# A change to a kernel

A Trainium2 kernel in Tile for eight cores. Each change is traced through the code before it is run; then its result is given, and at the end why.

## The inputs

From the reference program:

~~~python
kernel_name = 'mk_prb_d2_jaxref_r4_36f51a'
~~~

The reference program's inputs, by name, type and shape, before any split over the cores:

~~~text
L0_attn_x: bfloat16 [1, 2048, 512]
L0_attn_wq: bfloat16 [512, 512]
L0_attn_wk: bfloat16 [512, 128]
L0_attn_wv: bfloat16 [512, 128]
L0_attn_wo: bfloat16 [512, 512]
L0_ffn_W_up: bfloat16 [2048, 512]
L0_ffn_W_gate: bfloat16 [2048, 512]
L0_ffn_W_down: bfloat16 [512, 2048]
L1_attn_Wq: bfloat16 [512, 512]
L1_attn_bq: bfloat16 [512]
L1_attn_Wk: bfloat16 [512, 512]
L1_attn_bk: bfloat16 [512]
L1_attn_Wv: bfloat16 [512, 512]
L1_attn_bv: bfloat16 [512]
L1_attn_Wg: bfloat16 [512, 512]
L1_attn_bg: bfloat16 [512]
L1_ffn_Wa: bfloat16 [512, 1536]
L1_ffn_Wp: bfloat16 [512, 512]
L1_ffn_w_std: bfloat16 [16]
L1_ffn_w_rec: bfloat16 [16]
~~~

## The kernel

This version passes the check below.

~~~python
import math
import ml_dtypes
import numpy as np
import concourse.bass as bass
from concourse import mybir
from concourse.kernels.custom_comms.mesh import (
    tile_mesh_allgather_device,
    tile_mesh_alltoall_device,
    tile_mesh_reducescatter_device,
)
F32 = mybir.dt.float32
BF = mybir.dt.bfloat16
FH = mybir.dt.float16
ALU = mybir.AluOpType
ACT = mybir.ActivationFunctionType
AX = mybir.AxisListType
CORES = ("core_a", "core_b", "hbm")
GROUPS = [list(range(8))]
EPS = 1e-5
def input_shard_spec():
    return {
        "L0_attn_wq": (None, CORES),
        "L0_attn_wk": (None, CORES),
        "L0_attn_wv": (None, CORES),
        "L0_ffn_W_up": (CORES, None),
        "L0_ffn_W_gate": (CORES, None),
        "L0_ffn_W_down": (None, CORES),
        "L1_attn_Wq": (CORES, None),
        "L1_attn_Wk": (CORES, None),
        "L1_attn_Wv": (CORES, None),
        "L1_attn_Wg": (CORES, None),
        "L1_attn_bq": (CORES,),
        "L1_attn_bk": (CORES,),
        "L1_attn_bv": (CORES,),
        "L1_attn_bg": (CORES,),
        "L1_ffn_w_std": (CORES,),
        "L1_ffn_w_rec": (CORES,),
    }
def bc(ap, axis, n):
    a = ap.unsqueeze(axis)
    shape = list(a.shape)
    shape[axis] = n
    return a.to_broadcast(shape)
def kernel(tc, ins, outs):
    nc = tc.nc
    out = outs[0]
    x = ins["L0_attn_x"]
    V, S, P, T = nc.vector, nc.scalar, nc.gpsimd, nc.tensor
    eye = np.eye(128, dtype=np.float32)
    idx = np.arange(128)
    upper = (idx[:, None] <= idx[None, :]).astype(np.float32)
    freq = 10000.0 ** (-(np.arange(8, dtype=np.float32) * (2.0 / 16)))
    phase = np.arange(2048, dtype=np.float32)[:, None] * freq[None, :]
    low = np.concatenate([np.arange(64), np.arange(64)])
    mS, mT = np.where(upper.T > 0, 0.0, -1e30), np.where(upper > 0, 0.0, -1e30)
    c_bf = nc.inline_tensor(
        np.concatenate([eye[low], eye[low + 64], mS[low], mS[low + 64], mT[low], mT[low + 64], mS, mT,
                        np.ones((128, 128)), (idx[:, None] == 0) * np.ones((128, 128))], 1).astype(ml_dtypes.bfloat16), name="c_bf")
    c_id = nc.inline_tensor(eye.astype(ml_dtypes.bfloat16), name="c_id")
    c_fh = nc.inline_tensor(eye.astype(np.float16), name="c_fh")
    rope_t = np.stack([np.cos(phase), np.sin(phase)], 1).astype(np.float32)
    rope_t = rope_t.reshape(16, 128, 16).transpose(1, 0, 2).reshape(128, 256)
    c_f32 = nc.inline_tensor(
        np.ascontiguousarray(np.concatenate([upper, np.ones((128, 128)), eye, rope_t], 1).astype(np.float32)), name="c_f32")
    from contextlib import ExitStack
    with ExitStack() as es:
        pool = lambda name, bufs: es.enter_context(tc.tile_pool(name=name, bufs=bufs))
        cp = pool("const", 1)
        p1 = pool("work1", 1)
        p2 = pool("work2", 2)
        p4 = pool("work4", 4)
        pt_pool = pool("pt", 8)
        pst = es.enter_context(tc.psum_pool(name="pst", bufs=2))
        pmm = es.enter_context(tc.psum_pool(name="pmm", bufs=3))
        ppv = es.enter_context(tc.psum_pool(name="ppv", bufs=1))
        def mm():
            return pmm.tile([128, 512], F32, name="mm")
        def mmh(dt):
            return pmm.tile([128, 4, 128], dt, name="mm")
        cid = cp.tile([128, 128], BF, name="cid")
        cfh = cp.tile([128, 128], FH, name="cfh")
        cbf = cp.tile([128, 1280], BF, name="cbf")
        cf = cp.tile([128, 640], F32, name="cf")
        wqkv = cp.tile([128, 4, 96], BF, name="wqkv")
        S.dma_start(out=cid[:], in_=c_id[:, :])
        S.dma_start(out=wqkv[:, :, 0:64], in_=ins["L0_attn_wq"].rearrange("(k p) n -> p k n", p=128))
        S.dma_start(out=wqkv[:, :, 64:80], in_=ins["L0_attn_wk"].rearrange("(k p) n -> p k n", p=128))
        S.dma_start(out=wqkv[:, :, 80:96], in_=ins["L0_attn_wv"].rearrange("(k p) n -> p k n", p=128))
        xs = []
        for ch in range(4):
            t = p2.tile([128, 4, 512], BF, name="xs")
            xr = x[0, ch * 512:(ch + 1) * 512, :].rearrange("(t p) d -> p t d", p=128)
            if ch == 0:
                for h in range(2):
                    nc.sync.dma_start(out=t[:, 2 * h:2 * h + 2], in_=xr[:, 2 * h:2 * h + 2])
                S.dma_start(out=cf[:], in_=c_f32[:, :])
                S.dma_start(out=cfh[:], in_=c_fh[:, :])
                nc.sync.dma_start(out=cbf[:], in_=c_bf[:, :])
            else:
                nc.sync.dma_start(out=t[:], in_=xr)
            xs.append(t)
        idb = cid[:]
        h_e0, h_e1, h_s0, h_s1, h_t0, h_t1, maskS, maskST, onesb, e0 = (cbf[:, i * 128:(i + 1) * 128] for i in range(10))
        idh = cfh[:]
        tri, ones32, id32 = (cf[:, i * 128:(i + 1) * 128] for i in range(3))
        ropet = cf[:, 384:640].rearrange("p (t c f) -> p t c f", t=16, c=2)
        wraw = p1.tile([128, 3584], BF, name="pr1")
        wup = wraw[:, 0:1024].rearrange("p (a b) -> p a b", a=2)
        wgt = wraw[:, 1024:2048].rearrange("p (a b) -> p a b", a=2)
        wdn = wraw[:, 2048:3072].rearrange("p (a b) -> p a b", a=4)
        P.dma_start(out=wup, in_=ins["L0_ffn_W_up"].rearrange("(e p) d -> p e d", p=128))
        P.dma_start(out=wgt, in_=ins["L0_ffn_W_gate"].rearrange("(e p) d -> p e d", p=128))
        P.dma_start(out=wdn, in_=ins["L0_ffn_W_down"].rearrange("(k p) e -> p k e", p=128))
        pid = nc.sync.partition_id()
        pid4 = nc.sync.snap(pid % 4)
        xo = []
        for pc, off in enumerate((pid * 128, pid4 * 128 + 1024, pid4 * 128 + 1536)):
            t = cp.tile([128, 512], BF, name=f"xo{pc}")
            nc.sync.dma_start(out=t[:], in_=x[0, bass.ds(off, 128), :])
            xo.append(t)
        wo = cp.tile([128, 4, 512], BF, name="wo")
        nc.sync.dma_start(out=wo[:], in_=ins["L0_attn_wo"].rearrange("(k p) n -> p k n", p=128))
        wp = cp.tile([128, 4, 512], BF, name="wp")
        nc.sync.dma_start(out=wp[:], in_=ins["L1_ffn_Wp"].rearrange("(k p) n -> p k n", p=128))
        wl = [cp.tile([128, 512], BF, name=f"wl{i}") for i in range(2)]
        for i, nm in enumerate("qkvg"):
            nc.sync.dma_start(out=wl[i // 2][64 * (i % 2):64 * (i % 2) + 64, :], in_=ins["L1_attn_W" + nm][:, :])
        brow = cp.tile([128, 256], BF, name="brow")
        P.memset(brow[:], 0.0)
        for i, nm in enumerate("qkvg"):
            nc.sync.dma_start(out=brow[0:1, 64 * i:64 * i + 64], in_=ins["L1_attn_b" + nm][:].unsqueeze(0))
        wa = ins["L1_ffn_Wa"].rearrange("(k p) n -> p k n", p=128)
        was = cp.tile([128, 4, 192], BF, name="was")
        for o, w, base in ((0, 48, 0), (48, 48, 384), (96, 64, 768), (160, 16, 1280), (176, 16, 1408)):
            nc.sync.dma_start(out=was[:, :, o:o + w], in_=wa[:, :, bass.ds(pid * w + base, w)])
        wsr = cp.tile([128, 2, 2], BF, name="wsr")
        nc.sync.dma_start(out=wsr[:, 0, :], in_=ins["L1_ffn_w_std"][:].partition_broadcast(128))
        nc.sync.dma_start(out=wsr[:, 1, :], in_=ins["L1_ffn_w_rec"][:].partition_broadcast(128))
        zer = cp.tile([128, 512], FH, name="zer")
        P.memset(zer[:], 0.0)
        mhalf = cp.tile([128, 4], F32, name="mhalf")
        V.memset(mhalf[:], -0.5)
        half = cp.tile([128, 4], F32, name="half")
        V.memset(half[:], 0.5)
        cs_ps = mm()
        for k in range(4):
            T.matmul(cs_ps[:, 0:96], lhsT=onesb, rhs=wqkv[:, k, :], start=k == 0, stop=k == 3)
        csum = cp.tile([128, 96], F32, name="csum")
        V.tensor_copy(csum[:], cs_ps[:, 0:96])
        qT0 = [cp.tile([128, 2, 512], BF, name=f"qT_{c}") for c in range(4)]
        qT1 = [None] * 4
        kT0 = [cp.tile([128, 512], BF, name=f"kT0_{c}") for c in range(4)]
        v0 = [cp.tile([128, 4, 17], FH, name=f"v0_{c}") for c in range(4)]
        kT1 = [cp.tile([128, 2, 512], BF, name=f"kT1_{c}") for c in range(4)]
        v1 = [cp.tile([128, 4, 2, 33], FH, name=f"v1_{c}") for c in range(4)]
        xnT = {}
        qa0 = [cp.tile([128, 4, 4, 64], BF, name=f"qa0_{c}") for c in range(2)] * 2
        ka0 = [cp.tile([128, 4, 2, 64], BF, name=f"ka0_{c}") for c in range(2)] * 2
        qa1 = [cp.tile([128, 4, 2, 128], BF, name=f"qa1_{c}") for c in range(2)] * 2
        ka1 = [cp.tile([128, 4, 2, 128], BF, name=f"ka1_{c}") for c in range(2)] * 2
        for c in range(2):
            P.memset(qa0[c][:], 0.0)
            P.memset(ka0[c][:], 0.0)
            P.memset(ka0[c][:, :, :, 48:49], 1.0)
        for c in range(4):
            P.memset(v0[c][:, :, 16:17], 1.0)
        for c in range(2):
            P.memset(qa1[c][:], 0.0)
            P.memset(ka1[c][:], 0.0)
            P.memset(ka1[c][:, :, :, 96:97], 1.0)
        for c in range(4):
            P.memset(v1[c][:, :, :, 32:33], 1.0)
        def ln_stats(src, n):
            st = p2.tile([128, 4, 6], F32, name="bnst")
            mv = p2.tile([128, 4, 2], F32, name="bnmv")
            for t in range(n):
                V.bn_stats(out=st[:, t, :], in_=src[t])
                V.bn_aggr(out=mv[:, t, :], in_=st[:, t, :])
            ve = p2.tile([128, 4], F32, name="ve")
            V.tensor_scalar(ve[:, :n], mv[:, :n, 1], EPS, None, ALU.add)
            rs = p4.tile([128, 4], F32, name="rs")
            P.tensor_tensor(rs[:, :n], ve[:, :n], mhalf[:, :n], ALU.pow)
            nm = p4.tile([128, 4], F32, name="nm")
            V.tensor_scalar(nm[:, :n], mv[:, :n, 0], -1.0, None, ALU.mult)
            return rs, nm
        I32 = mybir.dt.int32
        kmax = {}
        def shift0(ch, rot, qa):
            sq = p1.tile([128, 4, 5, 16], F32, name="sq0")
            V.tensor_tensor(sq[:], rot[:].rearrange("p t (h d) -> p t h d", h=5), rot[:].rearrange("p t (h d) -> p t h d", h=5), ALU.mult)
            ns = p1.tile([128, 4, 5], F32, name="ns0")
            V.tensor_reduce(ns[:], sq[:], AX.X, ALU.add)
            km = p1.tile([128, 1], F32, name="km0")
            V.reduce_max(km[:], ns[:, :, 4], axis=AX.X)
            ps = mm()
            T.transpose(ps[0:1, 0:128], km[:], id32)
            kx = cp.tile([1, 1], F32, name=f"kx{ch}")
            V.reduce_max(kx[:], ps[0:1, 0:128], axis=AX.X)
            if ch:
                V.tensor_tensor(kx[:], kx[:], kmax[ch - 1][:], ALU.max)
            kmax[ch] = kx
            ps = mm()
            T.matmul(ps[:, 0:1], lhsT=ones32[0:1, :], rhs=kx[:], start=True, stop=True)
            kb = p1.tile([128, 1], F32, name="kb0")
            V.tensor_copy(kb[:], ps[:, 0:1])
            b2 = p1.tile([128, 4, 4], F32, name="b20")
            V.tensor_scalar(b2[:], ns[:, :, 0:4], kb[:, 0:1], None, ALU.mult)
            bi = p1.tile([128, 4, 4], I32, name="bi0")
            V.tensor_single_scalar(bi[:], b2[:].bitcast(I32), 1, ALU.logical_shift_right)
            bj = p1.tile([128, 4, 4], I32, name="bj0")
            V.tensor_scalar(bj[:], bi[:], float(0x1FBB4F2E), None, ALU.add)
            bb = bj[:].bitcast(F32)
            c1 = p1.tile([128, 4, 4], F32, name="c10")
            V.tensor_scalar(c1[:], bb, -1.04, 80.0, ALU.mult, ALU.add)
            V.scalar_tensor_tensor(qa[:, :, :, 48], bb, -0.4, c1[:], ALU.mult, ALU.min)
        def front0(ch):
            rs, nm = ln_stats([xs[ch][:, t, :] for t in range(4)], 4)
            xT = p1.tile([128, 4, 512], BF, name="xT")
            xnT[ch] = p2.tile([128, 4, 512], FH, name="xnT")
            for t in range(4):
                ps = mmh(BF)
                for k in range(4):
                    T.transpose(ps[:, k, :], xs[ch][:, t, k * 128:(k + 1) * 128], idb)
                nc.any.tensor_copy(xT[:, :, t * 128:(t + 1) * 128], ps[:])
            ps = mm()
            for t in range(4):
                for k in range(4):
                    T.matmul(ps[:, t * 96:(t + 1) * 96], lhsT=xT[:, k, t * 128:(t + 1) * 128], rhs=wqkv[:, k, :], start=k == 0, stop=k == 3)
            qkv = p1.tile([128, 4, 96], F32, name="qkv")
            for t in range(4):
                V.scalar_tensor_tensor(qkv[:, t, :], csum[:], nm[:, t:t + 1], ps[:, t * 96:(t + 1) * 96], ALU.mult, ALU.add)
            V.tensor_tensor(qkv[:], qkv[:], bc(rs[:], 2, 96), ALU.mult)
            cosr = bc(ropet[:, ch * 4:ch * 4 + 4, 0, :], 2, 5)
            sinr = bc(ropet[:, ch * 4:ch * 4 + 4, 1, :], 2, 5)
            qk = qkv[:, :, 0:80].rearrange("p t (h f c) -> p t h f c", h=5, c=2)
            a, b = qk[:, :, :, :, 0], qk[:, :, :, :, 1]
            rot = p1.tile([128, 4, 80], F32, name="rot")
            rv = rot[:].rearrange("p t (h f c) -> p t h f c", h=5, c=2)
            tm = p1.tile([128, 4, 4, 40], F32, name="ropetmp")
            tv = [tm[:, i].rearrange("p t (h f) -> p t h f", h=5) for i in range(4)]
            V.tensor_tensor(tv[0], a, cosr, ALU.mult)
            V.tensor_tensor(tv[1], b, sinr, ALU.mult)
            V.tensor_tensor(rv[:, :, :, :, 0], tv[0], tv[1], ALU.subtract)
            V.tensor_tensor(tv[2], a, sinr, ALU.mult)
            V.tensor_tensor(tv[3], b, cosr, ALU.mult)
            V.tensor_tensor(rv[:, :, :, :, 1], tv[2], tv[3], ALU.add)
            V.tensor_scalar(rot[:, :, 0:64], rot[:, :, 0:64], 0.25, None, ALU.mult)
            qa, ka = qa0[ch], ka0[ch]
            q4 = rot[:, :, 0:64].rearrange("p t (h d) -> p t h d", h=4)
            k4 = rot[:, :, 64:80]
            V.tensor_copy(qa[:, :, :, 0:16], q4)
            P.tensor_copy(qa[:, :, :, 32:48], qa[:, :, :, 0:16])
            V.tensor_tensor(qa[:, :, :, 16:32], q4, qa[:, :, :, 0:16], ALU.subtract)
            V.tensor_copy(ka[:, :, 0, 0:16], k4)
            V.tensor_tensor(ka[:, :, 0, 32:48], k4, ka[:, :, 0, 0:16], ALU.subtract)
            P.tensor_copy(ka[:, :, 0, 16:32], ka[:, :, 0, 0:16])
            P.tensor_copy(ka[:, :, 1, 0:48], ka[:, :, 0, 0:48])
            P.tensor_copy(v0[ch][:, :, 0:16], qkv[:, :, 80:96])
            shift0(ch, rot, qa)
            for pr in range(2):
                ps = mmh(BF)
                for t in range(4):
                    T.transpose(ps[:, t, :], qa[:, t, 2 * pr:2 * pr + 2, :].rearrange("p h c -> p (h c)"), idb)
                nc.any.tensor_copy(qT0[ch][:, pr, :], ps[:].rearrange("p t r -> p (t r)"))
            ps = mmh(BF)
            for t in range(4):
                T.transpose(ps[:, t, :], ka[:, t].rearrange("p h c -> p (h c)"), idb)
            nc.any.tensor_copy(kT0[ch][:], ps[:].rearrange("p t r -> p (t r)"))
            for t in range(4):
                xn = p2.tile([128, 512], FH, name="xn")
                V.tensor_scalar(xn[:], xs[ch][:, t, :], nm[:, t:t + 1], rs[:, t:t + 1], ALU.add, ALU.mult)
                ps = mmh(FH)
                for k in range(4):
                    T.transpose(ps[:, k, :], xn[:, k * 128:(k + 1) * 128], idh)
                nc.any.tensor_copy(xnT[ch][:, :, t * 128:(t + 1) * 128], ps[:])
        def attn(layer, b, slab, dst, exact=True):
            if layer == 0:
                heads, qT, kT, vv, qa, vw = 2, qT0, kT0, v0, qa0, 17
            else:
                heads, qT, kT, vv, qa, vw = 1, qT1, kT1, v1, qa1, 33
            rows = 128 // heads
            mcol = 48 if layer == 0 else 96
            nk = 4 * b + 4
            def kT_ap(r, c):
                return kT[c][r * rows:(r + 1) * rows, :] if layer == 0 else kT[c][:, slab, :]
            if not exact:
                qm = qT[b][:, slab, :]
            else:
                for ti in range(4):
                    for r in range(heads):
                        mp = p4.tile([128, 5], F32, name="mp")
                        n = 0
                        for c in range(b + 1):
                            w = 512 if c < b else 128 * (ti + 1)
                            ps = mm()
                            T.matmul(ps[:, :w], lhsT=qT[b][r * rows:(r + 1) * rows, slab, ti * 128:(ti + 1) * 128], rhs=kT_ap(r, c)[:, :w],
                                     start=True, stop=c < b)
                            if c == b and layer == 1:
                                T.matmul(ps[:, w - 128:w], lhsT=idb, rhs=maskS, start=False, stop=True)
                            if c == b and layer == 0:
                                rr = slice(r * 64, r * 64 + 64)
                                T.matmul(ps[:, w - 128:w], lhsT=h_e0[rr, :], rhs=h_s0[rr, :], start=False, stop=False)
                                T.matmul(ps[:, w - 128:w], lhsT=h_e1[rr, :], rhs=h_s1[rr, :], start=False, stop=True)
                            V.reduce_max(mp[:, n:n + 1], ps[:, :w], axis=AX.X)
                            n += 1
                        qs = qa[b][:, ti, 2 * slab + r, :] if layer == 0 else qa[b][:, ti, slab, :]
                        V.tensor_reduce(qs[:, mcol:mcol + 1], mp[:, :n], AX.X, ALU.max, negate=True)
                ps = mmh(BF)
                for t in range(4):
                    src = qa[b][:, t, 2 * slab:2 * slab + 2, :].rearrange("p h c -> p (h c)") if layer == 0 else qa[b][:, t, slab, :]
                    T.transpose(ps[:, t, :], src, idb)
                qmt = p2.tile([128, 512], BF, name="qm")
                V.tensor_copy(qmt[:], ps[:].rearrange("p t r -> p (t r)"))
                qm = qmt[:]
            pv = ppv.tile([128, 4, heads, vw], F32, name="pv")
            T.matmul(pv[:].rearrange("p t h c -> p (t h c)"), lhsT=zer[:, 0:128], rhs=zer[:, 0:4 * heads * vw], start=True, stop=False, skip_group_check=True)
            def pv_add(j, r, p_):
                va = vv[j // 4][:, j % 4, :] if layer == 0 else vv[j // 4][:, j % 4, slab, :]
                for ti in range(max(0, j - 4 * b), 4):
                    T.matmul(pv[:, ti, r, :], lhsT=p_[:, ti * 128:(ti + 1) * 128], rhs=va, start=False,
                             stop=j == 4 * b + ti, skip_group_check=True)
            if layer == 0:
                for j in range(nk):
                    d = j - 4 * b
                    c0 = 128 * d if d > 0 else 0
                    st = pst.tile([128, 2, 512], F32, name="st")
                    for r in range(2):
                        T.matmul(st[:, r, c0:], lhsT=kT_ap(r, j // 4)[:, (j % 4) * 128:(j % 4) * 128 + 128], rhs=qm[r * 64:(r + 1) * 64, c0:], start=True, stop=d < 0)
                    if d >= 0:
                        for r in range(2):
                            rr = slice(r * 64, r * 64 + 64)
                            T.matmul(st[:, r, c0:c0 + 128], lhsT=h_e0[rr, :], rhs=h_t0[rr, :], start=False, stop=False)
                            T.matmul(st[:, r, c0:c0 + 128], lhsT=h_e1[rr, :], rhs=h_t1[rr, :], start=False, stop=True)
                    p_ = pt_pool.tile([128, 2, 512], FH if exact else BF, name="pt")
                    S.activation(p_[:, :, c0:], st[:, :, c0:], ACT.Exp)
                    for r in range(2):
                        pv_add(j, r, p_[:, r, :])
            else:
                for j0 in range(0, nk, 2):
                    st = pst.tile([128, 2, 512], F32, name="st")
                    p_ = pt_pool.tile([128, 2, 512], FH, name="pt")
                    for jj in range(2):
                        j = j0 + jj
                        d = j - 4 * b
                        c0 = 128 * d if d > 0 else 0
                        T.matmul(st[:, jj, c0:], lhsT=kT_ap(0, j // 4)[:, (j % 4) * 128:(j % 4) * 128 + 128], rhs=qm[:, c0:], start=True, stop=d < 0)
                        if d >= 0:
                            T.matmul(st[:, jj, c0:c0 + 128], lhsT=idb, rhs=maskST, start=False, stop=True)
                            S.activation(p_[:, jj, c0:], st[:, jj, c0:], ACT.Exp)
                    if j0 < 4 * b:
                        S.activation(p_[:], st[:], ACT.Exp)
                    for jj in range(2):
                        pv_add(j0 + jj, 0, p_[:, jj, :])
            rec = p2.tile([128, 4, heads, 1], F32, name=f"rec{layer}")
            V.reciprocal(rec[:], pv[:, :, :, vw - 1:vw])
            V.tensor_tensor(dst, pv[:, :, :, 0:vw - 1], rec[:].to_broadcast([128, 4, heads, vw - 1]), ALU.mult)
        ffn = {}
        PIECE = (0, 0, 1, 2)
        def slot(ch):
            return (0, 4, 0, 4)[ch]
        def ffn_prep():
            sums = cp.tile([128, 4], F32, name="fsum")
            V.memset(sums[:], 0.0)
            for i, w in enumerate((wup, wgt, wdn)):
                V.tensor_reduce(sums[:, i:i + 1], w, AX.XY, ALU.add, apply_absolute_value=True)
            allsums = cp.tile([128, 8, 4], F32, name="fsums")
            tile_mesh_allgather_device(tc, allsums[:], sums[:], "R p f -> S p R f", replica_groups=GROUPS, stream="s")
            ps = mm()
            T.matmul(ps[:, 0:32], lhsT=ones32, rhs=allsums[:].rearrange("p r f -> p (r f)"), start=True, stop=True)
            sc = cp.tile([128, 4], F32, name="fsc")
            V.tensor_reduce(sc[:], ps[:, 0:32].rearrange("p (r f) -> p f r", r=8), AX.X, ALU.add)
            V.tensor_scalar(sc[:], sc[:], 1.0 / (2048 * 512), 1e-8, ALU.mult, ALU.add)
            th = cp.tile([128, 2, 4], F32, name="fth")
            V.tensor_scalar(th[:, 0, :], sc[:], 0.5, None, ALU.mult)
            V.tensor_scalar(th[:, 1, :], sc[:], -0.5, None, ALU.mult)
            osc = cp.tile([128, 1], F32, name="osc")
            V.tensor_tensor(osc[:], sc[:, 0:1], sc[:, 1:2], ALU.mult)
            V.tensor_tensor(osc[:], osc[:], sc[:, 2:3], ALU.mult)
            V.tensor_scalar(osc[:], osc[:], 0.5, None, ALU.mult)
            ffn["osc"] = osc
            ffn["hup"] = th[:, 0, 0:1]
            for i, (w, nm) in enumerate(((wup, "u"), (wgt, "g"), (wdn, "d"))):
                neg = p2.tile([128, 1024], BF, name="tmp2k")
                q = p2.tile([128, 1024], BF, name="tmp2k")
                wf = wraw[:, i * 1024:(i + 1) * 1024]
                V.tensor_scalar(neg[:], wf, th[:, 1, i:i + 1], None, ALU.is_lt)
                V.scalar_tensor_tensor(q[:], wf, th[:, 0, i:i + 1], neg[:], ALU.is_gt, ALU.subtract)
                if nm != "d":
                    wT = cp.tile([128, 4, 256], BF, name="wT" + nm)
                    for e in range(2):
                        ps = mmh(BF)
                        for k in range(4):
                            T.transpose(ps[:, k, :], q[:, e * 512 + k * 128:e * 512 + (k + 1) * 128], idb)
                        nc.any.tensor_copy(wT[:, :, e * 128:(e + 1) * 128], ps[:])
                else:
                    wT = cp.tile([128, 2, 512], BF, name="wT" + nm)
                    for e in range(2):
                        ps = mmh(BF)
                        for k in range(4):
                            T.transpose(ps[:, k, :], q[:, k * 256 + e * 128:k * 256 + (e + 1) * 128], idb)
                        nc.any.tensor_copy(wT[:, e, :], ps[:].rearrange("p k d -> p (k d)"))
                ffn[nm] = wT
        def ffn_chunk(ch, part):
            hid = p2.tile([128, 2, 512], BF, name="hid")
            for e in range(2):
                up = mm()
                for k in range(4):
                    T.matmul(up[:], lhsT=ffn["u"][:, k, e * 128:(e + 1) * 128], rhs=xnT[ch][:, k, :], start=k == 0, stop=k == 3)
                th = p1.tile([128, 512], F32, name="fth")
                S.activation(th[:], up[:], ACT.Tanh, scale=ffn["hup"])
                sl = p1.tile([128, 512], F32, name="fsl")
                V.scalar_tensor_tensor(sl[:], th[:], 1.0, up[:], ALU.add, ALU.mult)
                gt = mm()
                for k in range(4):
                    T.matmul(gt[:], lhsT=ffn["g"][:, k, e * 128:(e + 1) * 128], rhs=xnT[ch][:, k, :], start=k == 0, stop=k == 3)
                V.tensor_tensor(hid[:, e, :], sl[:], gt[:], ALU.mult)
            for t in range(4):
                dn = mm()
                for e in range(2):
                    T.matmul(dn[:], lhsT=hid[:, e, t * 128:(t + 1) * 128], rhs=ffn["d"][:, e, :], start=e == 0, stop=e == 1)
                V.tensor_scalar(part[:, slot(ch) + t, :], dn[:], ffn["osc"][:, 0:1], None, ALU.mult)
        w1 = cp.tile([128, 4, 448], BF, name="w1")
        cs1 = cp.tile([128, 4, 32], F32, name="cs1")
        def prep1():
            for i in range(2):
                ps = mmh(BF)
                for k in range(4):
                    T.transpose(ps[:, k, :], wl[i][:, k * 128:(k + 1) * 128], idb)
                nc.any.tensor_copy(w1[:, :, i * 128:(i + 1) * 128], ps[:])
            ra = cp.tile([128, 2, 2], F32, name="ra")
            P.tensor_scalar(ra[:, 0, :], wsr[:, 1, :], 0.1, None, ALU.is_gt)
            P.tensor_scalar(ra[:, 1, :], ra[:, 0, :], -1.0, 1.0, ALU.mult, ALU.add)
            sq = cp.tile([128, 2, 2], F32, name="sq1")
            P.tensor_scalar(sq[:], wsr[:], 1e-8, None, ALU.max)
            P.tensor_tensor(sq[:].rearrange("p a b -> p (a b)"), sq[:].rearrange("p a b -> p (a b)"), half[:], ALU.pow)
            for h in range(2):
                ql = was[:, :, 160 + 8 * h:168 + 8 * h]
                kl = was[:, :, 176 + 8 * h:184 + 8 * h]
                P.tensor_copy(w1[:, :, 256 + 32 * h:280 + 32 * h], was[:, :, 24 * h:24 * h + 24])
                P.tensor_copy(w1[:, :, 320 + 32 * h:344 + 32 * h], was[:, :, 48 + 24 * h:72 + 24 * h])
                t = p1.tile([128, 4, 4, 8], F32, name="seltmp")
                P.tensor_scalar(t[:, 0], kl, ra[:, 0, h:h + 1], None, ALU.mult)
                P.tensor_scalar(t[:, 1], ql, ra[:, 1, h:h + 1], None, ALU.mult)
                P.tensor_scalar(t[:, 2], ql, ra[:, 0, h:h + 1], None, ALU.mult)
                P.tensor_scalar(t[:, 3], kl, ra[:, 1, h:h + 1], None, ALU.mult)
                P.tensor_tensor(w1[:, :, 280 + 32 * h:288 + 32 * h], t[:, 0], t[:, 1], ALU.add)
                P.tensor_tensor(w1[:, :, 344 + 32 * h:352 + 32 * h], t[:, 2], t[:, 3], ALU.add)
                isq = 1.0 / math.sqrt(32.0)
                for (o, a, w) in ((0, 0, 24), (24, 1, 8)):
                    src = sq[:, a, h:h + 1].to_broadcast([128, w])
                    P.tensor_copy(cs1[:, 2 + h, o:o + w], src)
                    P.tensor_scalar(cs1[:, h, o:o + w], src, isq, None, ALU.mult)
            P.tensor_copy(w1[:, :, 384:448], was[:, :, 96:160])
        x1 = {}
        def mid(pc, o_rcv, ffn_sum):
            ps = mmh(FH)
            of = o_rcv[:].rearrange("p r c -> p (r c)")
            for k in range(4):
                T.transpose(ps[:, k, :], of[:, k * 128:(k + 1) * 128], idh)
            oT = p1.tile([128, 4, 128], FH, name="oT")
            V.tensor_copy(oT[:], ps[:])
            acc = mm()
            for k in range(4):
                T.matmul(acc[:], lhsT=oT[:, k, :], rhs=wo[:, k, :], start=k == 0, stop=k == 3)
            base = p2.tile([128, 512], F32, name="tmp2k")
            P.tensor_tensor(base[:], xo[pc][:], ffn_sum[:], ALU.add)
            x1[pc] = cp.tile([128, 512], F32, name=f"x1_{pc}")
            V.tensor_tensor(x1[pc][:], base[:], acc[:], ALU.add)
            rs, nm = ln_stats([x1[pc][:]], 1)
            xn = p2.tile([128, 512], FH, name="xn")
            V.tensor_scalar(xn[:], x1[pc][:], nm[:, 0:1], rs[:, 0:1], ALU.add, ALU.mult)
            ps = mmh(FH)
            for k in range(4):
                T.transpose(ps[:, k, :], xn[:, k * 128:(k + 1) * 128], idh)
            mine = p1.tile([128, 512], FH, name="xn1mine")
            V.tensor_copy(mine[:], ps[:].rearrange("p k r -> p (k r)"))
            every = p2.tile([128, 8, 512], FH, name="big8")
            tile_mesh_allgather_device(tc, every[:], mine[:], "R p f -> S p R f", replica_groups=GROUPS, stream="a")
            return every
        kvacc = cp.tile([128, 64], F32, name="kvacc")
        kv_state = {"n": 0}
        def front1(ch, every):
            snd = snds[PIECE[ch]]
            qT1[ch] = cp.tile([128, 2, 512], BF, name=f"qT_{ch}")
            pr = p1.tile([128, 4, 448], F32, name="pr1")
            for t in range(4):
                R = slot(ch) + t
                ps = mm()
                for k in range(4):
                    T.matmul(ps[:, 0:448], lhsT=every[:, R, k * 128:(k + 1) * 128], rhs=w1[:, k, :], start=k == 0, stop=False)
                T.matmul(ps[:, 0:256], lhsT=e0, rhs=brow[:], start=False, stop=True)
                nc.any.tensor_copy(pr[:, t, :], ps[:, 0:448])
            th = p1.tile([128, 4, 64], F32, name="gth")
            S.activation(th[:], pr[:, :, 192:256], ACT.Tanh, scale=0.5)
            kv = p1.tile([128, 4, 64], F32, name="kv")
            P.tensor_tensor(kv[:], pr[:, :, 64:128], pr[:, :, 128:192], ALU.mult)
            u = p1.tile([128, 4, 64], F32, name="gu")
            V.scalar_tensor_tensor(u[:], th[:], 1.0, pr[:, :, 0:64], ALU.add, ALU.mult)
            cum = mm()
            for t in range(4):
                first = kv_state["n"] == 0
                T.matmul(cum[:, t * 64:(t + 1) * 64], lhsT=tri, rhs=kv[:, t, :], start=True, stop=first)
                if not first:
                    T.matmul(cum[:, t * 64:(t + 1) * 64], lhsT=ones32, rhs=kvacc[:], start=False, stop=True)
                if first:
                    P.tensor_copy(kvacc[:], kv[:, t, :])
                else:
                    P.tensor_tensor(kvacc[:], kvacc[:], kv[:, t, :], ALU.add)
                kv_state["n"] += 1
            s0 = slot(ch)
            V.scalar_tensor_tensor(snd[:, s0:s0 + 4, 0:64], cum[:, 0:256].rearrange("p (t c) -> p t c", t=4), 0.5, u[:], ALU.mult, ALU.mult)
            P.tensor_copy(v1[ch][:, :, :, 0:32], pr[:, :, 384:448].rearrange("p t (h d) -> p t h d", h=2))
            qs = p2.tile([128, 4, 4, 32], F32, name="tmp2k")
            V.tensor_tensor(qs[:], pr[:, :, 256:384].rearrange("p t (h d) -> p t h d", h=4), bc(cs1[:], 1, 4), ALU.mult)
            qa, ka = qa1[ch], ka1[ch]
            q, k = qs[:, :, 0:2, :], qs[:, :, 2:4, :]
            V.memset(qa[:, :, :, 96:97], 0.0)
            V.tensor_copy(qa[:, :, :, 0:32], q)
            P.tensor_copy(qa[:, :, :, 64:96], qa[:, :, :, 0:32])
            V.tensor_tensor(qa[:, :, :, 32:64], q, qa[:, :, :, 0:32], ALU.subtract)
            V.tensor_copy(ka[:, :, :, 0:32], k)
            P.tensor_copy(ka[:, :, :, 32:64], ka[:, :, :, 0:32])
            V.tensor_tensor(ka[:, :, :, 64:96], k, ka[:, :, :, 0:32], ALU.subtract)
            for src, dst in ((qa, qT1[ch]), (ka, kT1[ch])):
                for h in range(2):
                    ps = mmh(BF)
                    for t in range(4):
                        T.transpose(ps[:, t, :], src[:, t, h, :], idb)
                    nc.any.tensor_copy(dst[:, h, :], ps[:].rearrange("p t r -> p (t r)"))
        def tail(pc, rcv):
            ps = mmh(FH)
            for k in range(4):
                T.transpose(ps[:, k, :], rcv[:, 1, 2 * k:2 * k + 2, :].rearrange("p r c -> p (r c)"), idh)
            yT = p1.tile([128, 4, 128], FH, name="yT")
            V.tensor_copy(yT[:], ps[:])
            acc = mm()
            for k in range(4):
                T.matmul(acc[:], lhsT=yT[:, k, :], rhs=wp[:, k, :], start=k == 0, stop=k == 3)
            base = p2.tile([128, 8, 64], F32, name="tmp2k")
            P.tensor_tensor(base[:], x1[pc][:].rearrange("p (r c) -> p r c", r=8), rcv[:, 0], ALU.add)
            fo = p1.tile([128, 512], BF, name="fo")
            V.tensor_tensor(fo[:], base[:].rearrange("p r c -> p (r c)"), acc[:], ALU.add)
            fin = p2.tile([128, 8, 512], BF, name="big8")
            tile_mesh_allgather_device(tc, fin[:], fo[:], "R p f -> S p R f", replica_groups=GROUPS, stream="a")
            r0, n, s0 = ((0, 8, 0), (1024, 4, 0), (1536, 4, 4))[pc]
            nc.sync.dma_start(out=out[0, r0:r0 + 128 * n, :].rearrange("(r p) d -> p r d", p=128), in_=fin[:, s0:s0 + n, :])
        def l0_attn(ch):
            s0 = slot(ch)
            for pr in range(2):
                attn(0, ch, pr, osnd[PIECE[ch]][:, s0:s0 + 4, 32 * pr:32 * pr + 32].rearrange("p t (h d) -> p t h d", h=2), exact=False)
        def l0_exchange(pc):
            tile_mesh_alltoall_device(tc, orcv[pc][:], osnd[pc][:], replica_groups=GROUPS, stream="a")
        def ffn_exchange(pc):
            part = p2.tile([128, 8, 512], BF, name="big8")
            if pc:
                P.memset(part[:, 4 - slot(pc + 1):8 - slot(pc + 1), :], 0.0)
            for ch in ((0, 1), (2,), (3,))[pc]:
                ffn_chunk(ch, part)
            tile_mesh_reducescatter_device(tc, fsum[pc][:], part[:].rearrange("p s f -> p (s f)"), "R p (S f) -> S p f", replica_groups=GROUPS)
        def l1_attn(ch):
            s0 = slot(ch)
            for h in range(2):
                attn(1, ch, h, snds[PIECE[ch]][:, s0:s0 + 4, 64 + 32 * h:96 + 32 * h].unsqueeze(2))
        def l1_out(pc):
            tile_mesh_alltoall_device(tc, rcvs[pc][:], snds[pc][:], "R p S (a c) -> S p a R c", sizes={"a": 2}, replica_groups=GROUPS, stream="a")
            tail(pc, rcvs[pc])
        osnd = [cp.tile([128, 8, 64], FH, name=f"osnd{pc}") for pc in range(3)]
        orcv = [p2.tile([128, 8, 64], FH, name="orcv") for pc in range(3)]
        fsum = [cp.tile([128, 512], BF, name=f"fsum{pc}") for pc in range(3)]
        snds = [cp.tile([128, 8, 128], FH, name=f"snd{pc}") for pc in range(3)]
        rcvs = [p2.tile([128, 2, 8, 64], FH, name="rcv") for pc in range(3)]
        for pc in (1, 2):
            z = 4 - slot(pc + 1)
            P.memset(osnd[pc][:, z:z + 4, :], 0.0)
            P.memset(snds[pc][:, z:z + 4, :], 0.0)
        front0(0)
        l0_attn(0)
        front0(1)
        l0_attn(1)
        ffn_prep()
        l0_exchange(0)
        ffn_exchange(0)
        front0(2)
        l0_attn(2)
        prep1()
        ev0 = mid(0, orcv[0], fsum[0])
        front1(0, ev0)
        front1(1, ev0)
        l0_exchange(1)
        ffn_exchange(1)
        front0(3)
        l0_attn(3)
        ev1 = mid(1, orcv[1], fsum[1])
        l1_attn(0)
        l0_exchange(2)
        ffn_exchange(2)
        l1_attn(1)
        l1_out(0)
        front1(2, ev1)
        l1_attn(2)
        ev2 = mid(2, orcv[2], fsum[2])
        l1_out(1)
        front1(3, ev2)
        l1_attn(3)
        l1_out(2)
~~~

## The check

Each version is built for the chip and then run in the instruction-level simulator with its race detector on. The run must end, and the outputs must be finite and agree with the reference within bounds. A version can fail by a data race, a semaphore race, a deadlock, NaN or inf, wrong values, a read of memory that it has not written, or a refusal by the build. The simulator fills memory that was never written with NaN and refuses most reads of bytes that still belong to an earlier tile. Tile gives a tile its slot at its first write; tiles of one tag take their slots in the order in which the code first writes them, while other ready work may be reordered; a deadlock over slots is found when the kernel is built.

## Change 1, to the kernel above

~~~diff
--- before.py
+++ after.py
@@ -86,19 +86,18 @@
         S.dma_start(out=wqkv[:, :, 0:64], in_=ins["L0_attn_wq"].rearrange("(k p) n -> p k n", p=128))
         S.dma_start(out=wqkv[:, :, 64:80], in_=ins["L0_attn_wk"].rearrange("(k p) n -> p k n", p=128))
         S.dma_start(out=wqkv[:, :, 80:96], in_=ins["L0_attn_wv"].rearrange("(k p) n -> p k n", p=128))
-        xs = []
-        for ch in range(4):
+        xs = {}
+        def load_x(ch):
             t = p2.tile([128, 4, 512], BF, name="xs")
             xr = x[0, ch * 512:(ch + 1) * 512, :].rearrange("(t p) d -> p t d", p=128)
-            if ch == 0:
-                for h in range(2):
-                    nc.sync.dma_start(out=t[:, 2 * h:2 * h + 2], in_=xr[:, 2 * h:2 * h + 2])
-                S.dma_start(out=cf[:], in_=c_f32[:, :])
-                S.dma_start(out=cfh[:], in_=c_fh[:, :])
-                nc.sync.dma_start(out=cbf[:], in_=c_bf[:, :])
-            else:
-                nc.sync.dma_start(out=t[:], in_=xr)
-            xs.append(t)
+            nc.sync.dma_start(out=t[:], in_=xr)
+            xs[ch] = t
+        load_x(0)
+        S.dma_start(out=cf[:], in_=c_f32[:, :])
+        S.dma_start(out=cfh[:], in_=c_fh[:, :])
+        nc.sync.dma_start(out=cbf[:], in_=c_bf[:, :])
+        for ch in range(1, 4):
+            load_x(ch)
         idb = cid[:]
         h_e0, h_e1, h_s0, h_s1, h_t0, h_t1, maskS, maskST, onesb, e0 = (cbf[:, i * 128:(i + 1) * 128] for i in range(10))
         idh = cfh[:]
@@ -147,8 +146,10 @@
             T.matmul(cs_ps[:, 0:96], lhsT=onesb, rhs=wqkv[:, k, :], start=k == 0, stop=k == 3)
         csum = cp.tile([128, 96], F32, name="csum")
         V.tensor_copy(csum[:], cs_ps[:, 0:96])
-        qT0 = [cp.tile([128, 2, 512], BF, name=f"qT_{c}") for c in range(4)]
+        qT0 = [None] * 4
         qT1 = [None] * 4
+        den = cp.tile([128, 4, 2, 4, 2], F32, name="den")
+        mode = {"exact": False}
         kT0 = [cp.tile([128, 512], BF, name=f"kT0_{c}") for c in range(4)]
         v0 = [cp.tile([128, 4, 17], FH, name=f"v0_{c}") for c in range(4)]
         kT1 = [cp.tile([128, 2, 512], BF, name=f"kT1_{c}") for c in range(4)]
@@ -215,6 +216,7 @@
             V.scalar_tensor_tensor(qa[:, :, :, 48], bb, -0.4, c1[:], ALU.mult, ALU.min)
         def front0(ch):
             rs, nm = ln_stats([xs[ch][:, t, :] for t in range(4)], 4)
+            qT0[ch] = cp.tile([128, 2, 512], BF, name=f"qT_{ch}")
             xT = p1.tile([128, 4, 512], BF, name="xT")
             xnT[ch] = p2.tile([128, 4, 512], FH, name="xnT")
             for t in range(4):
@@ -256,7 +258,10 @@
             P.tensor_copy(ka[:, :, 0, 16:32], ka[:, :, 0, 0:16])
             P.tensor_copy(ka[:, :, 1, 0:48], ka[:, :, 0, 0:48])
             P.tensor_copy(v0[ch][:, :, 0:16], qkv[:, :, 80:96])
-            shift0(ch, rot, qa)
+            if mode["exact"]:
+                V.memset(qa[:, :, :, 48:49], 0.0)
+            else:
+                shift0(ch, rot, qa)
             for pr in range(2):
                 ps = mmh(BF)
                 for t in range(4):
@@ -352,7 +357,12 @@
                     for jj in range(2):
                         pv_add(j0 + jj, 0, p_[:, jj, :])
             rec = p2.tile([128, 4, heads, 1], F32, name=f"rec{layer}")
-            V.reciprocal(rec[:], pv[:, :, :, vw - 1:vw])
+            if not exact:
+                V.tensor_copy(den[:, b, slab].unsqueeze(3), pv[:, :, :, vw - 1:vw])
+                V.tensor_scalar(rec[:], pv[:, :, :, vw - 1:vw], 1e-30, None, ALU.max)
+                V.reciprocal(rec[:], rec[:])
+            else:
+                V.reciprocal(rec[:], pv[:, :, :, vw - 1:vw])
             V.tensor_tensor(dst, pv[:, :, :, 0:vw - 1], rec[:].to_broadcast([128, 4, heads, vw - 1]), ALU.mult)
         ffn = {}
         PIECE = (0, 0, 1, 2)
@@ -547,8 +557,9 @@
         def l0_attn(ch):
             s0 = slot(ch)
             for pr in range(2):
-                attn(0, ch, pr, osnd[PIECE[ch]][:, s0:s0 + 4, 32 * pr:32 * pr + 32].rearrange("p t (h d) -> p t h d", h=2), exact=False)
+                attn(0, ch, pr, osnd[PIECE[ch]][:, s0:s0 + 4, 32 * pr:32 * pr + 32].rearrange("p t (h d) -> p t h d", h=2), exact=mode["exact"])
         def l0_exchange(pc):
+            orcv[pc] = p2.tile([128, 8, 64], FH, name="orcv")
             tile_mesh_alltoall_device(tc, orcv[pc][:], osnd[pc][:], replica_groups=GROUPS, stream="a")
         def ffn_exchange(pc):
             part = p2.tile([128, 8, 512], BF, name="big8")
@@ -562,44 +573,69 @@
             for h in range(2):
                 attn(1, ch, h, snds[PIECE[ch]][:, s0:s0 + 4, 64 + 32 * h:96 + 32 * h].unsqueeze(2))
         def l1_out(pc):
+            rcvs[pc] = p2.tile([128, 2, 8, 64], FH, name="rcv")
             tile_mesh_alltoall_device(tc, rcvs[pc][:], snds[pc][:], "R p S (a c) -> S p a R c", sizes={"a": 2}, replica_groups=GROUPS, stream="a")
             tail(pc, rcvs[pc])
         osnd = [cp.tile([128, 8, 64], FH, name=f"osnd{pc}") for pc in range(3)]
-        orcv = [p2.tile([128, 8, 64], FH, name="orcv") for pc in range(3)]
+        orcv = [None] * 3
         fsum = [cp.tile([128, 512], BF, name=f"fsum{pc}") for pc in range(3)]
         snds = [cp.tile([128, 8, 128], FH, name=f"snd{pc}") for pc in range(3)]
-        rcvs = [p2.tile([128, 2, 8, 64], FH, name="rcv") for pc in range(3)]
+        rcvs = [None] * 3
         for pc in (1, 2):
             z = 4 - slot(pc + 1)
             P.memset(osnd[pc][:, z:z + 4, :], 0.0)
             P.memset(snds[pc][:, z:z + 4, :], 0.0)
-        front0(0)
-        l0_attn(0)
-        front0(1)
-        l0_attn(1)
-        ffn_prep()
-        l0_exchange(0)
-        ffn_exchange(0)
-        front0(2)
-        l0_attn(2)
-        prep1()
-        ev0 = mid(0, orcv[0], fsum[0])
-        front1(0, ev0)
-        front1(1, ev0)
-        l0_exchange(1)
-        ffn_exchange(1)
-        front0(3)
-        l0_attn(3)
-        ev1 = mid(1, orcv[1], fsum[1])
-        l1_attn(0)
-        l0_exchange(2)
-        ffn_exchange(2)
-        l1_attn(1)
-        l1_out(0)
-        front1(2, ev1)
-        l1_attn(2)
-        ev2 = mid(2, orcv[2], fsum[2])
-        l1_out(1)
-        front1(3, ev2)
-        l1_attn(3)
-        l1_out(2)
+        def run(exact):
+            mode["exact"] = exact
+            kv_state["n"] = 0
+            if exact:
+                for ch in range(4):
+                    load_x(ch)
+            front0(0)
+            l0_attn(0)
+            front0(1)
+            l0_attn(1)
+            if not exact:
+                ffn_prep()
+            l0_exchange(0)
+            ffn_exchange(0)
+            front0(2)
+            l0_attn(2)
+            if not exact:
+                prep1()
+            ev0 = mid(0, orcv[0], fsum[0])
+            front1(0, ev0)
+            front1(1, ev0)
+            l0_exchange(1)
+            ffn_exchange(1)
+            front0(3)
+            l0_attn(3)
+            ev1 = mid(1, orcv[1], fsum[1])
+            l1_attn(0)
+            l0_exchange(2)
+            ffn_exchange(2)
+            l1_attn(1)
+            l1_out(0)
+            front1(2, ev1)
+            l1_attn(2)
+            ev2 = mid(2, orcv[2], fsum[2])
+            l1_out(1)
+            front1(3, ev2)
+            l1_attn(3)
+            l1_out(2)
+        run(False)
+        dmin = cp.tile([128, 1], F32, name="dmin")
+        V.tensor_reduce(dmin[:], den[:].rearrange("p a b c d -> p (a b c d)"), AX.X, ALU.min)
+        dall = cp.tile([128, 8], F32, name="dall")
+        tile_mesh_allgather_device(tc, dall[:], dmin[:], "R p f -> S p (R f)", replica_groups=GROUPS, stream="s")
+        V.tensor_reduce(dmin[:], dall[:], AX.X, ALU.min)
+        ps = mm()
+        T.transpose(ps[0:1, 0:128], dmin[:], id32)
+        dfl = cp.tile([1, 4], F32, name="dfl")
+        V.tensor_reduce(dfl[:, 0:1], ps[0:1, 0:128], AX.X, ALU.min)
+        V.tensor_scalar(dfl[:, 1:2], dfl[:, 0:1], 1e-30, None, ALU.is_lt)
+        fl = cp.tile([1, 1], I32, name="fl")
+        V.tensor_copy(fl[:], dfl[:, 1:2])
+        flag = nc.values_load(fl[0:1, 0:1], min_val=0, max_val=1)
+        with tc.If(flag > 0):
+            run(True)
~~~

### Trace

1. Hunks in diff order.
- `xs` becomes a dict filled by `load_x(ch)`; chunk 0 is loaded by one DMA instead of two halves. Tag "xs", two slots.
- `qT0` entries start as None; new const tiles `den` [128,4,2,4,2] F32 and a Python dict `mode`.
- `front0` allocates `qT0[ch]` under tag `qT_{ch}`, and either clears column 48 of `qa` or calls `shift0`.
- `attn` on the inexact path copies the denominator to `den`, clamps it at 1e-30 and inverts it in place.
- `l0_attn` passes `mode["exact"]`; `orcv` and `rcvs` are allocated at each exchange.
- The driver becomes `run(exact)`; `run(False)` is followed by a min reduction, an allgather, a flag, and `tc.If(flag > 0)` around `run(True)`.

2. The x loads. `load_x(0)` writes all of t[:, 0:4], the same bytes as the two halves. `cf`, `cfh` and `cbf` are still written right after it, before `load_x(1..3)`. With two slots, xs[2] is first written after xs[0] is released, whose last reader is the `xn` loop of `front0(0)`. That loop needs `cid`, `cfh`, `wqkv`, `cf` and `cbf`.
Could any of these sit behind the blocked load on the sync queue? `cbf` is issued on sync before chunk 1, and the others go on the scalar queue. `front0(0)` can therefore finish, and no ring forms.

3. `qT0`. Tag `qT_0` has one slot. Its sequence is now qT0[0] in `front0(0)`, qT1[0] in `front1(0)`, and inside the If qT0[0] and qT1[0] again.
Is each predecessor dead before the next first write? qT0[0] is last read in `l0_attn(0)`, which precedes `front1(0)`. qT1[0] is read in `l1_attn(0)`, before `run(True)`. For chunk 3, `front0(3)` and `l0_attn(3)` come before `front1(3,...)`. The lists are mutated in place, so `attn` sees the new tile. The order is sound.

4. `den`. For b=0, slab=0, `den[:, 0, 0]` is [128,4,2] and `.unsqueeze(3)` makes [128,4,2,1]; `pv[:, :, :, 16:17]` is [128,4,2,1]. The inexact calls in `run(False)` cover b=0..3 and slab=0,1, which is 8 x 8 = 64 floats, all of `den`. The later reduction over 64 values reads no unwritten byte.
VectorE reads PSUM with one tensor input in each of `tensor_copy` and `tensor_scalar`, and writes SBUF F32. The Trainium skill's PSUM page allows such a read. `rec` is [128,4,2,1] in layer 0, and the in-place reciprocal has identical input and output patterns.
The clamp leaves a healthy denominator unchanged, so `dst` gets the same value as before. Layer 1 calls `attn` with the default `exact=True` and keeps the old line.

5. Exchange tiles. `orcv[pc]` is assigned just before its alltoall. The readers `mid(0, orcv[0], ...)`, `mid(1, orcv[1], ...)` and `mid(2, orcv[2], ...)` all follow `l0_exchange(pc)` in the driver, so no None is subscripted. `rcvs[pc]` is written and read within `l1_out`. Slots go by first write, so both tags keep their old sequence.

6. The flag chain. `dmin` [128,1] is written by `tensor_reduce`, then gathered to `dall` [128,8]: "R p f -> S p (R f)" with R=8, f=1 gives 8 columns, all written. The second `tensor_reduce` overwrites `dmin`, which the gather reads as its source. Could it overtake the send? It reads `dall`, and both tiles are operands that Tile tracks, so the write waits on the gather.
`T.transpose(ps[0:1, 0:128], dmin[:], id32)` has the form and dtype that `shift0` uses for `km`. The `tensor_reduce` with min reads one PSUM row of 128 values written by that transpose. `dfl[:, 0:1]` is written before `is_lt` reads it, `dfl[:, 1:2]` before `fl` copies it, and columns 2:4 are never read. `I32` is bound in the kernel body before this point.
The gathered minimum covers all ranks, so every core gets the same flag. Divergent branches, and a collective with a missing peer, are excluded.

7. Does the flag fire? The shift is min(-0.4·bb, 80 - 1.04·bb), with bb near |q||k|max. A denominator below 1e-30, about e^-69, needs 1.4·bb above 69, so bb near 49 or more, with scores opposed to the bound. The input distribution is not printed, so either branch must be examined.

8. `run(True)`, layer 0. `kv_state["n"] = 0` makes the first `kvacc` write a copy again. `V.memset(qa[:, :, :, 48:49], 0.0)` clears the old shift before the transposes, so qT0 scores are unshifted.
In `attn` with ti=0, r=1, b=0: w=128, and lhsT is qT rows 64:128 against `kT_ap(1, 0)[:, :128]`, K=64 on both. Masks use `h_e0[64:128]`, `h_s0[64:128]` and the second half, which assemble maskS. `mp[:, 0:1]` is written and n=1, then negated into `qa[b][:, 0, 2*slab+1, 48:49]`. For b=3 n reaches 4, inside `mp`'s five columns.
The r=0 and r=1 groups use different row tiles. Are they in one bank? Each takes its own `mm()` tile, and two live tiles never share a bank. The transposes into `qm` then see all eight maxima of that slab. Column 48 of `ka` is 1.0, so the score gets minus the max, and exp stays at or below about 1. `p_` is FH, the same size as BF under tag "pt".

9. `run(True)`, the rest. `ffn["u"]`, `ffn["g"]`, `ffn["d"]`, `w1` and `cs1` are const tiles still held. `wraw`, overwritten by tag "pr1", is read only in `ffn_prep`, which is skipped. The zero halves of `osnd[1]`, `osnd[2]`, `snds[1]` and `snds[2]` are never overwritten: osnd[1] is zero in 4:8 and written in 0:4, osnd[2] the other way round.
`x1_{pc}` is reallocated in one slot, and its former reader `tail(pc)` ran in the first pass. The "big8" sequence repeats that of `run(False)`. The second output write is a tracked access to the same DRAM tensor.

10. Collectives inside the If. Is there an increment or ready signal that fires only on one side? The block is scheduled as one unit and all cores agree on the flag, so peers enter together or not at all. No kernel collective follows the If whose count could depend on the branch. How `tile_mesh_*` behaves under a condition is not printed, and the Trainium skill does not say.

11. Space. New tiles are `den` at 256 bytes, `dall` at 32 and three tiny ones. `run(True)` adds no new tag, since "mp" and "qm" already serve layer 1. Growth is a few hundred bytes to perhaps 1 KiB with padding, against printed tiles of roughly 184 KiB out of about 208. It fits.

12. Weighing. The first pass computes what the old version did, the flag is uniform, and the fallback is self-consistent if taken. The riskiest new access is the reduction over `den`, closed by the full 4 x 2 coverage of `den[:, b, slab]`. What remains open is the builder's treatment of collectives within `tc.If`, where a refusal or a hang would appear. The forecast is a pass.

Verdict before the run: it passes the check (chance of passing: 62 in 100).

### Result

The version passed the check.

## Why change 1 passed

A near version deadlocked:

~~~text
concourse.bass_interp.DeadlockException: Deadlock detected!
Tile orcv_241 (needed by I-2677, InstRemoteDMABroadcastHostgenTriggerAnt from custom_comms/mesh.py::135) is waiting for a slot of tag 'orcv' (without tag= or offset=, a tile's tag is its name) of pool 'work2' (bufs=2); all of that tag's slots are held by orcv_239, orcv_240.
Tile pv_3244 (needed by I-3245, InstMatmult from kernel.py::321) is waiting for a slot of tag 'pv' (without tag= or offset=, a tile's tag is its name) of pool 'ppv' (bufs=1); all of that tag's slots are held by pv_3106.
If the tiles on a line above must be live at the same time, raise bufs= for their tag or give some of them another tag.
[cut]
~~~

From that version to this one:

~~~diff
--- before.py
+++ after.py
@@ -560,4 +560,5 @@
                 attn(0, ch, pr, osnd[PIECE[ch]][:, s0:s0 + 4, 32 * pr:32 * pr + 32].rearrange("p t (h d) -> p t h d", h=2), exact=mode["exact"])
         def l0_exchange(pc):
+            orcv[pc] = p2.tile([128, 8, 64], FH, name="orcv")
             tile_mesh_alltoall_device(tc, orcv[pc][:], osnd[pc][:], replica_groups=GROUPS, stream="a")
         def ffn_exchange(pc):
@@ -573,11 +574,12 @@
                 attn(1, ch, h, snds[PIECE[ch]][:, s0:s0 + 4, 64 + 32 * h:96 + 32 * h].unsqueeze(2))
         def l1_out(pc):
+            rcvs[pc] = p2.tile([128, 2, 8, 64], FH, name="rcv")
             tile_mesh_alltoall_device(tc, rcvs[pc][:], snds[pc][:], "R p S (a c) -> S p a R c", sizes={"a": 2}, replica_groups=GROUPS, stream="a")
             tail(pc, rcvs[pc])
         osnd = [cp.tile([128, 8, 64], FH, name=f"osnd{pc}") for pc in range(3)]
-        orcv = [p2.tile([128, 8, 64], FH, name="orcv") for pc in range(3)]
+        orcv = [None] * 3
         fsum = [cp.tile([128, 512], BF, name=f"fsum{pc}") for pc in range(3)]
         snds = [cp.tile([128, 8, 128], FH, name=f"snd{pc}") for pc in range(3)]
-        rcvs = [p2.tile([128, 2, 8, 64], FH, name="rcv") for pc in range(3)]
+        rcvs = [None] * 3
         for pc in (1, 2):
             z = 4 - slot(pc + 1)
~~~

The easiest place to break was the tag "orcv" of pool `work2`, two slots, once the driver can run twice. The passing version makes a fresh tile in each exchange: `orcv[pc] = p2.tile([128, 8, 64], FH, name="orcv")`. Each run then has three tiles, each written by its alltoall and last read by the transposes in `mid(pc, ...)`. The third is first written in `l0_exchange(2)`, after `mid(0, orcv[0], fsum[0])`, so a slot is free; in `run(True)` the same order repeats with new tiles.

The near version made the three tiles once, in `orcv = [p2.tile(...) for pc in range(3)]`, and `rcvs` likewise. With `run` called twice, orcv[0] and orcv[1] are used again inside the If, so their last access lies after orcv[2]'s first write in `run(False)`. Neither slot can be released in time. The message says so: `orcv_241` waits while `orcv_239` and `orcv_240` hold both slots. These are the three list entries: by the diff, no other line of the near version makes a tile of that name. The `pv_3244` line is likely a follow-on of the stalled exchange. `rcvs` has the same shape of fault, but the printed part of the message does not show it.

The rule comes from the message and the language: a slot is held until its tile's last accessor.

On a chip. No chip run of this version is shown, and a pass in the simulator leaves that open.

The trace in hindsight. The forecast was right. Step 5 covers the deciding lines, but closes too thinly: "both tags keep their old sequence" is true of first writes and omits the point that matters, tile lifetime across the two runs, where three tiles reused by `run(True)` would need three slots of two. Step 6's "every core gets the same flag" holds, since the minimum is taken over the gathered values of all eight cores. Step 7's "with scores opposed to the bound" is too narrow: from bb of about 144 the shift 80 - 1.04·bb is itself below -69, so scores near zero can be enough. Step 2 names five tiles for the `xn` loop, but the loop itself reads only `cfh` of them; the other four are read earlier, in `front0(0)` or for `csum`, and its conclusion stands. Step 8's "K=64" and n=4 recount correctly, as does step 4's 64 floats. Step 11's "roughly 184 KiB" was not itemised; the pass confirms only that it fits. Step 10's doubt, collectives within `tc.If`, rested on unprinted code; the build accepts it. Whether the If arm was taken in the run, and so whether the simulator ran those collectives, is not shown.

To carry over. When straight-line kernel code is wrapped in a function that is traced twice, check every tile created outside it under a rotating tag: reuse in the second trace extends its lifetime past later first writes of that tag, so count live tiles against `bufs`.
